# A change to a kernel

A Trainium2 kernel in raw Bass. Each change is traced through the code before it is run; then its result is given, and at the end why.

## The inputs

The reference program's inputs, by name, type and shape:

~~~text
L0_attn_x: float32 [4, 2048, 256]
L0_attn_c_attn_w: float32 [768, 256]
L0_attn_c_attn_b: float32 [768]
L0_attn_q2l_w: float32 [32, 16]
L0_attn_q2l_b: float32 [32]
L0_attn_kv2l_w: float32 [32, 16]
L0_attn_kv2l_b: float32 [32]
L0_attn_l2o_w: float32 [16, 32]
L0_attn_l2o_b: float32 [16]
L0_attn_wqk_w: float32 [32, 32]
L0_attn_wqk_b: float32 [32]
L0_attn_cproj_w: float32 [256, 256]
L0_attn_cproj_b: float32 [256]
L0_ffn_rw1: float32 [256, 1024]
L0_ffn_rb1: float32 [1024]
L0_ffn_rw2: float32 [1024, 8]
L0_ffn_rb2: float32 [8]
L0_ffn_ew1: float32 [8, 256, 1024]
L0_ffn_eb1: float32 [8, 1024]
L0_ffn_ew2: float32 [8, 1024, 256]
L0_ffn_eb2: float32 [8, 256]
~~~

## The kernel

This version passes the check below. Parts that the changes do not touch are left out, as marked.

~~~python
from contextlib import ExitStack
import numpy as np
import concourse.bass as bass
from concourse import mybir
F32 = mybir.dt.float32
F32R = mybir.dt.float32r
BF16 = mybir.dt.bfloat16
U32 = mybir.dt.uint32
ALU = mybir.AluOpType
ACT = mybir.ActivationFunctionType
AX = mybir.AxisListType
P = 128
B, T, C = 4, 2048, 256
N = B * T
H, HD, L = 16, 16, 32
HG = P // L
G = H // HG
CH = 512
NC = T // CH
TT = CH // P
KC = C // P
# ... lines 22 to 34 left out
    def sem(self, name):
        return self.ctx.enter_context(self.nc.semaphore(f"{self.stage}_{name}"))
def project_heads(nc, a, d):
# ... lines 38 to 40 left out
    with ExitStack() as ctx:
        s = Scope(nc, ctx, "proj")
        sb, ps, sem = s.sb, s.ps, s.sem
# ... lines 44 to 82 left out
        consts_in = sem("consts_in")
        filled = sem("filled")
        folded = sem("folded")
# ... lines 86 to 110 left out
        loads = [
# ... lines 112 to 139 left out
        def _(pool):
            def load(chunk, buf):
                pool.dma_start(xt[:, buf], xt_src[chunk]).then_inc(xt_in[buf], 16)
            def low_x(c):
# ... lines 144 to 151 left out
                if more:
                    pool.wait_ge(x_split, chunks(c, 1, 1))
                    load(nxt, buf)
# ... lines 155 to 161 left out
            load(0, 0)
            load(1, 1)
# ... lines 164 to 166 left out
        def _(sp):
            for dst, src in loads:
                sp.dma_start(dst, src).then_inc(consts_in, 16)
# ... lines 170 to 192 left out
        def _(pe):
            pe.wait_ge(consts_in, 16 * len(loads))
# ... lines 195 to 199 left out
            last.then_inc(folded, 1)
            nc.tensor.matmul(fin_q[:, 0:G], fold_q[:], b_cq[:], start=True, stop=True)
            nc.tensor.matmul(fin_q[:, G:2 * G], fold_k[:], b_ck[:], start=True, stop=True)
            nc.tensor.matmul(fin_k[:, 0:P], rot[:, 0], wqk[:], start=True, stop=True).then_inc(folded, 1)
# ... lines 204 to 247 left out
        def _(act):
# ... lines 249 to 274 left out
            act.wait_ge(consts_in, 16 * len(loads))
# ... lines 276 to 281 left out
        def _(dve):
# ... lines 283 to 286 left out
            dve.wait_ge(consts_in, 16 * len(loads))
            dve.wait_ge(folded, 2)
# ... lines 289 to 292 left out
            for high, _, src in split:
                nc.vector.tensor_copy(high, src).then_inc(high_weights, 1)
            nc.vector.tensor_copy(rot_r[:], rot[:, 1]).then_inc(weights_ready, 1)
            for i, (high, low, src) in enumerate(split):
                dve.wait_ge(high_weights, i + 1)
                nc.vector.tensor_tensor(low, src, high.bitcast(F32), ALU.subtract).then_inc(weights_ready, 1)
            nc.vector.tensor_scalar(b_q[:], fin_q[:, 0:G], b_small[:, 0:1], None, ALU.add).then_inc(weights_ready, 1)
            nc.vector.tensor_scalar(b_k[:], fin_q[:, G:2 * G], b_small[:, 1:2], None, ALU.add).then_inc(weights_ready, 1)
            dve.wait_ge(filled, 3)
            dve.wait_ge(weights_ready, WEIGHTS)
            def rope(c):
# ... lines 304 to 307 left out
                for i, (x, bias, table, dst) in enumerate(outs):
# ... lines 309 to 312 left out
                    nc.vector.scalar_tensor_tensor(dst, lat[par][x][:], bias[:, g:g + 1], table[:, at],
                                                   ALU.add, ALU.mult).then_inc(roped, 1)
            def finish(c):
# ... lines 316 to 318 left out
                nc.vector.tensor_tensor(k_full[:, par], fin_k[:], k_cos[:, c[1] % OPS], ALU.add).then_inc(k_full_done, 1)
# ... lines 320 to 326 left out
            def values(c):
                buf = c[1] // G % 2
                for pair in range(2):
                    dve.wait_ge(v_ready, chunks(c, 2, pair + 1))
                    dve.wait_ge(v_out[buf], chunks(c, 16 * G, FREE, bufs=2))
                    for t in range(2):
                        last = nc.vector.tensor_tensor(
                            v_tok[:, buf, 2 * pair + t, :, 0:HD],
                            v_ps[pair][:, t, :].rearrange("p (h e) -> p h e", e=HD),
                            b_v[:].rearrange("p (h e) -> p h e", e=HD), ALU.add)
# ... lines 337 to 350 left out
KS = [(p, c, kt) for p in range(2) for c in range(NC) for kt in range(TT * (c + 1))]
KSG = len(KS) // 2
MU = [(c, j, t, kb) for c in range(NC) for j in range(HG) for t in range(TT) for kb in range(c + 1)]
MUG = len(MU)
PER_STEP = MUG // KSG
LEAD = 5 * HG * TT
CHUNK_END = [TT * (c + 1) * (c + 2) // 2 for c in range(NC)]
MU_END = [HG * TT * (c + 1) * (c + 2) // 2 for c in range(NC)]
def maxima_ending(k):
    done = LEAD + PER_STEP * (k + 1)
# ... lines 361 to 364 left out
def attend(nc, a, d):
    ITS = SLOTS // 2
    NK = len(KS)
    with ExitStack() as ctx:
        s = Scope(nc, ctx, "att")
        sb, ps, sem = s.sb, s.ps, s.sem
# ... lines 371 to 385 left out
        score_ps = [ps(f"score{i}", [P, CH]) for i in range(3)]
# ... lines 387 to 389 left out
        consts_in = sem("consts_in")
# ... lines 391 to 400 left out
        exped = sem("exped")
# ... lines 402 to 411 left out
        loads = [(mask_f[:], a["mask"]), (ident[:], a["ident"])]
# ... lines 413 to 415 left out
        def misc_uses():
            out = []
            for k in range(NK):
# ... lines 419 to 423 left out
            if maxima_ending(NK - 1) is not None:
                out.append(("max", maxima_ending(NK - 1)))
# ... lines 426 to 432 left out
        def max_bank(u):
            return (u - LEAD) % 3
        uses = misc_uses()
        assert len(uses) == MISC_BODY, uses
        def first_of_chunk(k):
            return KS[k][2] == 0
        def chunk_step(k):
            return NC * KS[k][0] + KS[k][1]
        def last_step(n):
            return (n // NC) * KSG + CHUNK_END[n % NC]
        def load(sp, slot, par, c):
            for dst, f in ((q_st[0:L, c], 0), (q_st[L:2 * L, c], 0), (q_st[2 * L:3 * L, c], 1),
                           (k_st[0:L, par, c], 2), (k_st[L:2 * L, par, c], 3), (k_st[2 * L:3 * L, par, c], 2)):
                sp.dma_start(dst.bitcast(F32), qk_src[slot, c, f]).then_inc(loaded[c], 16)
            sp.dma_start(v_st[:, par, c], d["v"][slot, c]).then_inc(loaded[c], 16)
        def put_shift(sp, m):
            for row, src in ((3 * L, max_high), (3 * L + 1, max_low)):
                sp.dma_start(q_st[row:row + 1, m % NC].rearrange("p j (t n) -> p (j t) n", n=P).bitcast(F32),
                             src[:, m % 2].bitcast(F32)).then_inc(shift_in[m % 2], 16)
        @block.sync
        def _(sp):
            for dst, src in loads:
                sp.dma_start(dst, src).then_inc(consts_in, 16)
            for c in range(NC):
                load(sp, 0, 0, c)
# ... lines 458 to 460 left out
            with sp.Fori(0, B) as b, sp.Fori(0, G // 2) as gp:
# ... lines 462 to 464 left out
                for k in range(NK + 1):
                    n = chunk_step(k - 1) if k else None
                    if k and (k == NK or first_of_chunk(k)):
                        sp.wait_ge(weighted, it * NK + k)
                        load(sp, slot[n // NC + 1], (n // NC + 1) % 2, n % NC)
                    m = maxima_ending(k - 1) if k else None
                    if m is not None:
                        sp.wait_ge(max_split, it * (2 * NC) + (m + 1 + FREE))
                        put_shift(sp, m)
                    n = 2 * NC - 1 if k == NK else sums_at(k)
                    if n is not None:
                        sp.wait_ge(y_done, it * (2 * NC) + (n + 1 + FREE))
                        sp.dma_start(d["y"][b, n % NC, :, :, bass.ds(cols[n // NC], HG * HD)],
                                     y[:, n % 2].rearrange("p t j e -> p t (j e)")).then_inc(y_out[n % 2], 16)
            for i in range(2):
                sp.wait_ge(y_out[i], 16 * ITS * NC + FREE)
            for c in range(NC):
                sp.wait_ge(loaded[c], 112 * (SLOTS + 1))
            for i in range(2):
                sp.wait_ge(shift_in[i], 32 * (ITS * NC + 1))
        @block.tensor
        def _(pe):
            def max_unit(base, u, wait_free=True):
                group, r = divmod(u, MUG)
                c, j, t, kb = MU[r]
                par = group % 2
                if r == 0 or MU[r - 1][0] != c:
                    pe.wait_ge(loaded[c], base * (2 * 112) + 112 * (group + 1))
                if wait_free:
                    pe.wait_ge(unit_reduced, base * (2 * MUG) + (u - 1 if (u - LEAD) % (2 * MUG) < 2 else u - 2))
                width = CH if kb < c else (t + 1) * P
                out = max_ps[max_bank(u)]
                last = nc.tensor.matmul(out[:, 0:width], q_st[0:3 * L, c, j, t * P:(t + 1) * P],
                                        k_st[0:3 * L, par, kb, j, 0:width], start=True, stop=(kb < c))
                if kb == c:
                    last = nc.tensor.matmul(out[:, width - P:width], ident_b[:], mask[:], start=False, stop=True)
                last.then_inc(unit_scored, 1)
            def misc_free(it, use):
                before = [what for what, _ in uses[:max(use - MISC_HEAD, 0)]]
                if use:
                    pe.wait_ge(max_split, it * (2 * NC) + ((min(use, MISC_HEAD) + before.count("max")) + FREE))
                if use >= MISC_HEAD:
                    pe.wait_ge(y_done, it * (2 * NC) + (before.count("sum") + FREE))
            def transpose_max(it, m, use):
                pe.wait_ge(max_combined, it * (2 * NC) + (m + 1))
                misc_free(it, use)
                nc.tensor.transpose(misc[0:HG * TT, 0:P], neg_max[:, m % 2], ident[:]).then_inc(misc_ready, 1)
            def turn_sums(it, n, use):
                pe.wait_ge(acc_read, it * (2 * NC) + (n + 1))
                misc_free(it, use)
                for t in range(TT):
                    last = nc.tensor.transpose(misc[:, t * P:(t + 1) * P], y_raw[:, n % 2, t * P:(t + 1) * P], ident[:])
# ... lines 517 to 532 stand in the diff
                p, c, kt = KS[k]
                diag = kt >= TT * c
                pe.wait_ge(exped, exps_through(HG * (k + 1)))
                if diag:
                    before = (NC * p + c) * TT + (kt - TT * c)
                    pe.wait_ge(masked, it * (2 * NC * TT) + (before + 1))
                if kt == 0 and k:
                    pe.wait_ge(acc_read, it * (2 * NC) + (NC * p + c))
                q0 = max(kt - TT * c, 0) * P
                for j in range(HG):
                    last = nc.tensor.matmul(acc[j * L:(j + 1) * L, q0:CH], v_st[:, p, kt // TT, kt % TT, j * L:(j + 1) * L],
                                            probs[:, k % 4, j, q0:CH], start=(kt == 0), stop=(kt == TT * (c + 1) - 1),
                                            skip_group_check=True)
                last.then_inc(weighted, 1)
            pe.wait_ge(consts_in, 16 * len(loads))
            pe.wait_ge(ones_set, 3)
            for u in range(LEAD):
                max_unit(0, u, wait_free=(u >= 2))
# ... lines 551 to 570 stand in the diff
                if maxima_ending(NK - 1) is not None:
# ... lines 572 to 577 stand in the diff
                act.wait_ge(weighted, it * NK + last_step(n))
                act.wait_ge(y_done, it * (2 * NC) + (max(n - 1, 0) + FREE))
                nc.scalar.activation(y_raw[:, n % 2], acc[:], ACT.Copy).then_inc(acc_read, 1)
            with act.Fori(0, ITS) as it:
                for k in range(NK):
                    p, c, kt = KS[k]
                    q0 = max(kt - TT * c, 0) * P
                    if k >= 4:
                        act.wait_ge(weighted, it * NK + (k - 3))
                    for j in range(HG):
                        act.wait_ge(scored, it * (HG * NK) + (HG * k + j + 1))
                        nc.scalar.activation(probs[:, k % 4, j, q0:CH], score_ps[(HG * k + j) % 3][:, q0:CH],
                                             ACT.Exp).then_inc(exped, 1)
                    if k and first_of_chunk(k):
                        read_acc(it, chunk_step(k) - 1)
                read_acc(it, 2 * NC - 1)
        @block.gpsimd
        def _(pool):
            zero = pool.to_reg(0.0)
            with pool.Fori(0, ITS) as it:
                for k in range(NK):
                    p, c, kt = KS[k]
                    if kt < TT * c:
                        continue
                    q0 = (kt - TT * c) * P
                    pool.wait_ge(exped, it * (HG * NK) + HG * (k + 1))
                    pool.sem_inc(edge_due, 1)
                    edge = probs[:, k % 4, :, q0:q0 + P]
                    nc.gpsimd.affine_select(out=edge, in_=edge, pattern=[[0, HG], [1, P]], compare_op=ALU.is_ge,
                                            fill=zero, base=0, channel_multiplier=-1).then_inc(masked, 1)
        @block.vector
        def _(dve):
            nc.vector.memset(k_st[3 * L:3 * L + 2].bitcast(F32), 1.0).then_inc(ones_set, 1)
            dve.wait_ge(consts_in, 16 * len(loads))
            nc.vector.tensor_copy(mask[:], mask_f[:]).then_inc(ones_set, 1)
            nc.vector.tensor_copy(ident_b[:], ident[:]).then_inc(ones_set, 1)
            def reduce_unit(base, u):
                r = u % MUG
                c, j, t, kb = MU[r]
                m = NC * (u // MUG) + c
                width = CH if kb < c else (t + 1) * P
                dve.wait_ge(unit_scored, base * (2 * MUG) + (u + 1))
                nc.vector.tensor_reduce(partial_max[:, m % 2, j * TT + t, kb:kb + 1], max_ps[max_bank(u)][:, 0:width],
                                        AX.X, ALU.max).then_inc(unit_reduced, 1)
            def combine_max(base, m, units):
                dve.wait_ge(unit_reduced, base * (2 * MUG) + units)
# ... lines 624 to 642 left out
            for u in range(LEAD):
# ... lines 644 to 648 left out
            with dve.Fori(0, ITS) as it:
                use = 0
                for k in range(NK):
                    for i in range(PER_STEP):
                        reduce_unit(it, LEAD + PER_STEP * k + i)
# ... lines 654 to 659 left out
                    if maxima_ending(k) is not None:
                        combine_max(it, maxima_ending(k), LEAD + PER_STEP * (k + 1))
                if maxima_ending(NK - 1) is not None:
                    split_max(it, maxima_ending(NK - 1), MISC_HEAD + use)
# ... lines 664 to 666 left out
SUBS = 2
DROPPED = 65536
def mix_and_route(nc, a, d, keep_on_chip):
# ... lines 670 to 673 left out
    with ExitStack() as ctx:
        s = Scope(nc, ctx, "mix")
        sb, ps, sem = s.sb, s.ps, s.sem
# ... lines 677 to 681 left out
        cproj_b = sb("cproj_b", [P, C])
# ... lines 683 to 689 left out
        fold8 = sb("fold8", [P, E])
        before_f = sb("before_f", [P, P])
        before = sb("before", [P, P], BF16)
        ones_b = sb("ones_b", [P, P], BF16)
        rev = sb("rev", [P, E])
        head_map = sb("head_map", [64, 64])
        bias_col = sb("bias_col", [64, P])
        ones = sb("ones", [64, P])
        w_out = sb("w_out", [P, KC, C])
        b_out = sb("b_out", [P, C])
        eps = sb("eps", [P, 1])
        zero_rows = sb("zero_rows", [P, 2048])
        yr = sb("yr", [P, SUBS, TT, C])
        yt = sb("yt", [P, KC, CH])
        xr = sb("xr", [P, SUBS, TT, C])
        xb = sb("xb", [P, SUBS, TT, C])
        z = sb("z", [P, SUBS, TT, C])
        x1 = sb("x1", [P, ROUND, TT, C])
        stats = sb("stats", [P, SUBS, TT, 6])
        moments = sb("moments", [P, SUBS, TT, 2])
        std = sb("std", [P, SUBS, TT])
        rstd = sb("rstd", [P, SUBS, TT])
        shift = sb("shift", [P, SUBS, TT])
        x1t_high = sb("x1t_high", [P, KC, CH], F32R)
        x1t_low = sb("x1t_low", [P, KC, CH], F32R)
        hid = sb("hid", [P, MC, CH])
        l2 = sb("l2", [P, CH])
        logits = sb("logits", [P, TT, E])
        rest = sb("rest", [P, TT, E])
        top = sb("top", [P, 2, TT])
        cand = sb("cand", [P, 2, TT, E])
        rank = sb("rank", [P, 2, TT])
        hot = sb("hot", [P, 2, TT, E])
        hot_b = sb("hot_b", [P, SUBS, TT, E], BF16)
        seen = sb("seen", [P, E])
        seen_add = sb("seen_add", [P, E])
        seen_b = sb("seen_b", [P, SUBS, E], BF16)
        at_pos = sb("at_pos", [P, 2, TT, E])
        pos = sb("pos", [P, 2 * TT])
        fits = sb("fits", [P, 2 * TT])
        slot = sb("slot", [P, 2 * TT])
        off = sb("off", [P, 2 * TT])
        clipped = sb("clipped", [P, 2 * TT])
        scatter_idx = sb("scatter_idx", [P, SUBS, 2 * TT], U32)
        mix_ps = [ps(f"mix{i}", [P, 2, C]) for i in range(2)]
        xt_ps = [ps(f"xt{i}", [P, CH]) for i in range(2)]
# ... lines 736 to 741 stand in the diff
        disp_zeroed = sem("disp_zeroed")
        chunk_in = [sem(f"chunk_in{i}") for i in range(SUBS)]
        biased = sem("biased")
        mixed = sem("mixed")
        z_done = sem("z_done")
        stats_done = sem("stats_done")
        moments_done = sem("moments_done")
        aggr_due = sem("aggr_due")
        std_done = sem("std_done")
        rstd_done = sem("rstd_done")
        norm_ready = sem("norm_ready")
        x1_done = sem("x1_done")
        turned = sem("turned")
        high_done = sem("high_done")
        rw1_split = sem("rw1_split")
        turned_copied = sem("turned_copied")
        x1t_split = sem("x1t_split")
        hid_ready = sem("hid_ready")
        hid_done = sem("hid_done")
        l2_ready = sem("l2_ready")
        l2_copied = sem("l2_copied")
        logits_ready = sem("logits_ready")
        step_done = sem("step_done")
        hot_done = sem("hot_done")
        pos_ready = sem("pos_ready")
        pos_read = sem("pos_read")
        slots_done = sem("slots_done")
        scatter_due = sem("scatter_due")
        scattered = [sem(f"scattered{i}") for i in range(ROUND)]
        rows_free = sem("rows_free")
        x1_out = [sem(f"x1_out{i}") for i in range(ROUND)]
        for free in (z_done, turned_copied, l2_copied, pos_read, *x1_out, hid_ready, logits_ready, x1_done,
                     hid_done, mixed, x1t_split):
            nc.sync.sem_inc(free, FREE)
        nc.sync.sem_inc(rows_free, ROUND)
        block = ctx.enter_context(nc.Block())
        loads = [
            (l2o[:], a["l2o"]), (kv2l[:], a["kv2l"]), (kv2l_b[:], a["kv2l_b"]), (l2o_b[:], a["l2o_b"]),
            (cproj[:], a["cproj_t"].rearrange("(g r) n -> r g n", r=64)), (cproj_b[:], a["cproj_b"]),
            (rw1[:], a["rw1"].rearrange("(k p) n -> p k n", p=P)), (rb1[:], a["rb1"]),
# ... lines 782 to 787 stand in the diff
        x_src = a["x"].rearrange("(i t p) c -> i p t c", p=P, t=TT)
        def after(c, k):
            return c[0], c[1] + k
        def count(c, per, plus=0, bufs=1):
            body, r = c
            return body * (ROUND // bufs * per) + (r // bufs * per + plus)
        def run_steps(engine, step):
            step((0, 0))
            with engine.Fori(0, BODIES) as it:
                for r in range(1, ROUND + 1):
                    step((it, r))
            for c in range(BODIES * ROUND + 1, NCH):
                step((0, c))
        def is_first(c):
            return isinstance(c[0], int) and c[1] == 0
        def is_last(c, ahead):
            return isinstance(c[0], int) and c[1] + ahead >= NCH
        @block.sync
        def _(sp):
            def load(chunk, buf):
                sp.dma_start(yr[:, buf], d["y"].rearrange("b c p t n -> (b c) p t n")[chunk]).then_inc(chunk_in[buf], 16)
                sp.dma_start(xr[:, buf], x_src[chunk]).then_inc(chunk_in[buf], 16)
            def store(c, chunk):
# ... lines 811 to 820 stand in the diff
            sp.wait_ge(turned, KC)
            sp.wait_ge(biased, 1)
            load(2, 0)
            store((0, 0), 0)
            def step(c):
                chunk = {k: c[0] * ROUND + (c[1] + k) for k in (1, 3)}
                if not isinstance(c[0], int):
                    chunk = {k: sp.snap(v) for k, v in chunk.items()}
                if not is_last(c, 3):
                    sp.wait_ge(turned, count(c, 2 * KC, 3 * KC))
                    sp.wait_ge(biased, count(c, 1, 2))
                    load(chunk[3], (c[1] + 3) % SUBS)
                if not is_last(c, 1):
                    store(after(c, 1), chunk[1])
                if not is_first(c):
                    done = after(c, -1)
                    sp.wait_ge(scattered[done[1] % ROUND], count(done, 16 * 2 * TT, 16 * 2 * TT, bufs=ROUND))
                    sp.sem_inc(rows_free, 1)
            run_steps(sp, step)
            for i in range(ROUND):
                sp.wait_ge(x1_out[i], 16 * NCH // ROUND + FREE)
        @block.gpsimd
        def _(pool):
            pool.memset(eps[:], EPS).then_inc(set_up, 1)
            pool.memset(ones[:], 1.0).then_inc(set_up, 1)
            pool.memset(seen[:], 0.0).then_inc(set_up, 1)
# ... lines 847 to 853 stand in the diff
                pool.wait_ge(chunk_in[sub], count(c, 32, 32, bufs=SUBS))
                if c[1] >= SUBS:
                    pool.wait_ge(z_done, count(c, 2, 2 - 2 * SUBS + FREE))
                nc.gpsimd.tensor_tensor(xb[:, sub], xr[:, sub], b_out[:].unsqueeze(1).broadcast_to([P, TT, C]),
                                        ALU.add).then_inc(biased, 1)
            def scatter(c):
                pool.wait_ge(slots_done, count(c, 1, 1))
                pool.sem_inc(scatter_due, 1)
                pool.wait_ge(disp_zeroed, 16 * E)
                for kt in range(2 * TT):
                    pool.indirect_dma_start(
                        d["disp"], bass.IndirectOffsetOnAxis(ap=scatter_idx[:, c[1] % SUBS, kt:kt + 1], axis=0),
                        x1[:, c[1] % ROUND, kt % TT, :], None, bounds_check=last_slot, oob_is_err=False,
                    ).then_inc(scattered[c[1] % ROUND], 16)
            def step(c):
                if not is_first(c):
                    scatter(after(c, -1))
                if not is_last(c, 2):
                    bias(after(c, 2))
            bias((0, 0))
            bias((0, 1))
            run_steps(pool, step)
            scatter((0, NCH - 1))
            for i in range(ROUND):
# ... lines 878 to 884 stand in the diff
            pe.wait_ge(folded, 3)
            for g in range(G):
                half = 64 * (g % 2)
                nc.tensor.matmul(mix_ps[1][half:half + 64, g // 2, :], head_map[:], cproj[:, g], start=True, stop=True)
            for g in range(G):
# ... lines 890 to 895 stand in the diff
                    for t in range(TT):
                        last = nc.tensor.transpose(xt_ps[k][:, t * P:(t + 1) * P], source(t)[:, k * P:(k + 1) * P], ident[:])
                    last.then_inc(turned, 1)
            def turn_x1(c):
                pe.wait_ge(x1_done, count(c, TT, TT + FREE))
                turn(lambda t: x1[:, c[1] % ROUND, t], lambda k: pe.wait_ge(turned_copied, count(c, KC, k + 1 + FREE)))
            def turn_y(c):
                pe.wait_ge(chunk_in[c[1] % SUBS], count(c, 32, 32, bufs=SUBS))
                turn(lambda t: yr[:, c[1] % SUBS, t], lambda k: None if is_first(c) else
                     pe.wait_ge(x1t_split, count(c, KC, k + 1 - KC + FREE)))
            def mix(c):
                pe.wait_ge(turned_copied, count(c, KC, KC + FREE))
                for i in range(2):
                    if not is_first(c):
                        pe.wait_ge(z_done, count(c, 2, i - 1 + FREE))
                    for t in range(2):
                        for k in range(KC):
                            last = nc.tensor.matmul(mix_ps[i][:, t, :], yt[:, k, (2 * i + t) * P:(2 * i + t + 1) * P],
                                                    w_out[:, k], start=(k == 0), stop=(k == KC - 1))
                    last.then_inc(mixed, 1)
            def router(c, m):
                if m == 0:
                    pe.wait_ge(x1t_split, count(c, 2, 2 + FREE))
                if not is_first(c) or m >= 2:
                    pe.wait_ge(hid_done, count(c, MC, m - 1 + FREE))
                terms = [(w, x, k) for k in range(KC) for w, x in ((rw1_high, x1t_high), (rw1_high, x1t_low), (rw1_low, x1t_high))]
                for i, (w, x, k) in enumerate(terms):
                    last = nc.tensor.matmul(hid_ps[m % 2][:], w[:, k, m * P:(m + 1) * P], x[:, k, :],
                                            start=(i == 0), stop=(i == len(terms) - 1))
                last.then_inc(hid_ready, 1)
            def router_out(c):
                pe.wait_ge(hid_done, count(c, MC, MC + FREE))
                pe.wait_ge(l2_copied, count(c, 1, FREE))
                for m in range(MC):
                    j = m % HG
                    last = nc.tensor.matmul(l2_ps[j * L:(j + 1) * L, :], rw2[:, m, :], hid[:, m, :],
                                            start=(m < HG), stop=(m >= HG), skip_group_check=True)
                last.then_inc(l2_ready, 1)
                pe.wait_ge(l2_copied, count(c, 1, 1 + FREE))
                pe.wait_ge(pos_read, count(c, 1, FREE))
                for t in range(TT):
                    last = nc.tensor.matmul(small[:, 0, t, :], l2[:, t * P:(t + 1) * P], fold8[:], start=True, stop=True)
                last.then_inc(logits_ready, 1)
            def positions(c):
                pe.wait_ge(hot_done, count(c, 1, 1))
                for t in range(TT):
                    nc.tensor.matmul(small[:, 1, t, :], before[:], hot_b[:, c[1] % SUBS, t, :], start=True, stop=False)
                    for t0 in range(t):
                        nc.tensor.matmul(small[:, 1, t, :], ones_b[:], hot_b[:, c[1] % SUBS, t0, :], start=False, stop=False)
                    last = nc.tensor.matmul(small[:, 1, t, :], ones_b[:], seen_b[:, c[1] % SUBS, :], start=False, stop=True)
                last.then_inc(pos_ready, 1)
            def step(c):
                ahead = not is_last(c, 1)
                turn_x1(c)
                if ahead:
                    turn_y(after(c, 1))
                for m in range(MC):
                    router(c, m)
                    if m == 1 and ahead:
                        mix(after(c, 1))
                    if m == 1 and not is_first(c):
                        positions(after(c, -1))
                router_out(c)
            turn_y((0, 0))
            mix((0, 0))
            run_steps(pe, step)
            positions((0, NCH - 1))
# ... lines 963 to 969 stand in the diff
                nc.scalar.activation(std[:, c[1] % SUBS], moments[:, c[1] % SUBS, :, 1], ACT.Sqrt,
                                     bias=eps[:]).then_inc(std_done, 1)
            def norm(c, tiles):
                sub, buf = c[1] % SUBS, c[1] % ROUND
                act.wait_ge(norm_ready, count(c, 1, 1))
                act.wait_ge(rows_free, count(c, 1, 1))
                act.wait_ge(x1_out[buf], count(c, 16, FREE, bufs=ROUND))
                for t in tiles:
                    nc.scalar.activation(x1[:, buf, t], z[:, sub, t], ACT.Identity, bias=shift[:, sub, t:t + 1],
                                         scale=rstd[:, sub, t:t + 1]).then_inc(x1_done, 1)
            def copy_y(c):
                for k in range(KC):
                    act.wait_ge(turned, count(c, 2 * KC, k + 1))
                    if not is_first(c):
                        act.wait_ge(mixed, count(c, 2, FREE))
                    nc.scalar.activation(yt[:, k], xt_ps[k][:], ACT.Copy).then_inc(turned_copied, 1)
            def step(c):
                ahead = not is_last(c, 1)
                for k in range(KC):
                    act.wait_ge(turned, count(c, 2 * KC, KC + k + 1))
                    act.wait_ge(hid_ready, count(c, MC, FREE))
                    nc.scalar.activation(x1t_high[:, k], xt_ps[k][:], ACT.Copy).then_inc(high_done, 1)
                if ahead:
                    copy_y(after(c, 1))
                for m in range(MC):
                    act.wait_ge(hid_ready, count(c, MC, m + 1 + FREE))
                    nc.scalar.activation(hid[:, m], hid_ps[m % 2][:], ACT.Relu, bias=rb1[:, m:m + 1]).then_inc(hid_done, 1)
                    if m == 4 and ahead:
                        deviation(after(c, 1))
                    if m >= 5 and ahead:
                        norm(after(c, 1), range(m - 5, TT if m == MC - 1 else m - 4))
                act.wait_ge(l2_ready, count(c, 1, 1))
                act.wait_ge(logits_ready, count(c, 1, FREE))
                nc.scalar.activation(l2[:], l2_ps[:], ACT.Copy).then_inc(l2_copied, 1)
            copy_y((0, 0))
            deviation((0, 0))
            norm((0, 0), range(TT))
            run_steps(act, step)
        @block.vector
# ... lines 1009 to 1022 stand in the diff
                for k in range(KC):
                    dve.wait_ge(high_done, count(c, KC, k + 1))
                    nc.vector.tensor_tensor(x1t_low[:, k], xt_ps[k][:], x1t_high[:, k].bitcast(F32),
                                            ALU.subtract).then_inc(x1t_split, 1)
            def moments_of(c):
                sub = c[1] % SUBS
                for i in range(2):
                    dve.wait_ge(mixed, count(c, 2, i + 1 + FREE))
                    dve.wait_ge(biased, count(c, 1, 1))
                    if c[1] >= SUBS:
                        dve.wait_ge(x1_done, count(c, TT, TT - TT * SUBS + FREE))
                    nc.vector.tensor_tensor(z[:, sub, 2 * i:2 * i + 2], mix_ps[i][:], xb[:, sub, 2 * i:2 * i + 2],
                                            ALU.add).then_inc(z_done, 1)
                for t in range(TT):
                    if t % 2 == 0:
                        dve.wait_ge(z_done, count(c, 2, t // 2 + 1 + FREE))
                    nc.vector.bn_stats(stats[:, sub, t], z[:, sub, t]).then_inc(stats_done, 1)
                for t in range(TT):
                    dve.wait_ge(stats_done, count(c, TT, t + 1))
                    dve.sem_inc(aggr_due, 1)
                    nc.vector.bn_aggr(moments[:, sub, t], stats[:, sub, t]).then_inc(moments_done, 1)
                dve.wait_ge(std_done, count(c, 1, 1))
                nc.vector.reciprocal(rstd[:, sub], std[:, sub]).then_inc(rstd_done, 1)
                dve.wait_ge(rstd_done, count(c, 1, 1))
                nc.vector.scalar_tensor_tensor(shift[:, sub], moments[:, sub, :, 0], -1.0, rstd[:, sub],
                                               ALU.mult, ALU.mult).then_inc(norm_ready, 1)
            STEPS = 22
            def chained(c, first, steps):
                for i, issue in enumerate(steps):
                    issue().then_inc(step_done, 1)
                    dve.wait_ge(step_done, count(c, STEPS, first + i + 1))
                return len(steps)
            rev_b = rev[:].unsqueeze(1).broadcast_to([P, TT, E])
            def wide(ap):
                return ap.unsqueeze(2).broadcast_to([P, TT, E])
            def choose(c):
                dve.wait_ge(logits_ready, count(c, 1, 1 + FREE))
                v = nc.vector
                sub, ci = c[1] % SUBS, c[0] * ROUND + c[1]
                n = chained(c, 0, [lambda: v.tensor_tensor(logits[:], small[:, 0], rb2[:], ALU.add)])
                for k, vals in enumerate((logits, rest)):
                    n += chained(c, n, [
                        lambda: v.tensor_reduce(top[:, k], vals[:], AX.X, ALU.max),
                        lambda: v.tensor_tensor(cand[:, k], vals[:], wide(top[:, k]), ALU.is_equal),
                        lambda: v.tensor_tensor(cand[:, k], cand[:, k], rev_b, ALU.mult),
                        lambda: v.tensor_reduce(rank[:, k], cand[:, k], AX.X, ALU.max),
                        lambda: v.tensor_tensor(hot[:, k], wide(rank[:, k]), rev_b, ALU.is_equal),
                    ])
                    if k == 0:
                        n += chained(c, n, [
                            lambda: v.scalar_tensor_tensor(rest[:], hot[:, 0], -3.0e38, logits[:], ALU.mult, ALU.add)])
# ... lines 1074 to 1076 left out
                nc.vector.tensor_tensor(hot_b[:, sub], hot[:, 0], hot[:, 1], ALU.add).then_inc(hot_done, 1)
                dve.wait_ge(hot_done, count(c, 1, 1))
                n += chained(c, n, [
                    lambda: v.tensor_reduce(seen_add[:], hot_b[:, sub].rearrange("p t e -> p e t"), AX.X, ALU.add),
                    lambda: v.tensor_tensor(seen[:], seen[:], seen_add[:], ALU.add)])
                return n
            def place(c, n):
# ... lines 1084 to 1091 left out
                n += chained(c, n, [
                    lambda: v.tensor_reduce(pos[:], at_pos[:].rearrange("p k t e -> p (k t) e"), AX.X, ALU.add),
                    lambda: v.tensor_scalar(fits[:], pos[:], float(CAP), None, ALU.is_lt),
                    lambda: v.tensor_scalar(off[:], fits[:], -float(DROPPED), float(DROPPED + E * CAP), ALU.mult, ALU.add),
                    lambda: v.scalar_tensor_tensor(slot[:], flat, -float(CAP), pos[:], ALU.mult, ALU.add)])
                dve.wait_ge(rows_free, count(c, 1, ROUND - 1))
                n += chained(c, n, [
                    lambda: v.tensor_tensor(scatter_idx[:, sub], slot[:], off[:], ALU.add),
                    lambda: v.tensor_scalar(clipped[:], pos[:], float(CAP - 1), float(E * CAP), ALU.min, ALU.add)])
                v.tensor_copy(kept[:, ci], fits[:])
                v.scalar_tensor_tensor(gather_idx[:, ci], flat, -float(CAP), clipped[:], ALU.mult, ALU.add).then_inc(slots_done, 1)
# ... lines 1103 to 1114 left out
def experts(nc, a, d):
    ITS = E // SUBS
    HALVES = SUBS * CAP // CH
    with ExitStack() as ctx:
        s = Scope(nc, ctx, "exp")
        sb, ps, sem = s.sb, s.ps, s.sem
# ... lines 1121 to 1136 left out
        xt_ps = [ps(f"xt{i}", [P, CH]) for i in range(KC)]
# ... lines 1138 to 1164 left out
        def _(sp):
            def load_rows(h, q):
                sp.dma_start(rows[:, q], rows_src[h]).then_inc(rows_in[q], 16)
            def load_weights(e, sub):
                for dst, src in ((w1[:, sub], a["ew1"][e].rearrange("(k p) n -> p k n", p=P)),
                                 (w2[:, sub], a["ew2"][e].rearrange("(m p) n -> p m n", p=P))):
                    sp.dma_start(dst, src).then_inc(w_in[sub], 16)
            def load_biases(e, sub):
                for dst, src in ((b1[:, sub], a["eb1"][e]), (b2[:, sub], a["eb2"][e])):
                    sp.dma_start(dst, src).then_inc(b_in[sub], 16)
# ... lines 1175 to 1200 left out
        def _(pe):
            pe.wait_ge(ident_in, 16)
            def turn(it, q):
                pe.wait_ge(rows_in[q % HALVES], it * 16 + 16 * (q // HALVES + 1))
                for k in range(KC):
                    pe.wait_ge(turned_copied, it * (KC * HALVES) + ((KC * q + max(k - 1, 0) if q or k else 0) + FREE))
                    for t in range(TT):
                        last = nc.tensor.transpose(xt_ps[k][:, t * P:(t + 1) * P], rows[:, q % HALVES, t, k * P:(k + 1) * P], ident[:])
# ... lines 1209 to 1244 left out
        def _(act):
# ... lines 1246 to 1251 left out
            def rows_of(it, q):
                for k in range(KC):
                    act.wait_ge(turned, it * (KC * HALVES) + (KC * q + k + 1))
                    act.wait_ge(hid_ready, it * (MC * HALVES) + (max(MC * (q - 1), 0) + FREE))
                    nc.scalar.activation(rows_high[:, q % 2, k], xt_ps[k][:], ACT.Copy).then_inc(rows_high_done, 1)
# ... lines 1257 to 1274 left out
        def _(dve):
# ... lines 1276 to 1280 left out
            def rows_of(it, q):
                for k in range(KC):
                    dve.wait_ge(rows_high_done, it * (KC * HALVES) + (KC * q + k + 1))
                    nc.vector.tensor_tensor(rows_low[:, q % 2, k], xt_ps[k][:], rows_high[:, q % 2, k].bitcast(F32),
                                            ALU.subtract).then_inc(turned_copied, 1)
            def add_bias(it, q):
# ... lines 1287 to 1289 left out
                for i in range(2):
                    dve.wait_ge(eo_ready, it * (2 * HALVES) + (2 * q + i + 1 + FREE))
                    nc.vector.tensor_tensor(eo[:, q % 2, 2 * i:2 * i + 2], eo_ps[i][:],
                                            b2[:, q // 2].unsqueeze(1).broadcast_to([P, 2, C]), ALU.add).then_inc(eo_done, 1)
# ... lines 1294 to 1307 left out
def combine(nc, a, d, keep_on_chip, out):
# ... lines 1309 to 1311 left out
    with ExitStack() as ctx:
        s = Scope(nc, ctx, "fin")
        sb, sem = s.sb, s.sem
# ... lines 1315 to 1353 left out
        def _(pool):
            pool.memset(eps[:], EPS).then_inc(set_up, 1)
            for ci in range(NCH):
                if ci >= SUBS:
                    pool.wait_ge(z_done, TT * (ci - 1))
                for kt in range(2 * TT):
                    pool.indirect_dma_start(
                        eo[:, ci % SUBS, kt, :], None, d["eo"],
                        bass.IndirectOffsetOnAxis(ap=gather_idx[:, ci, kt:kt + 1], axis=0),
                    ).then_inc(gathered[ci % SUBS], 16)
        @block.sync
        def _(sp):
            def load(ci, sub):
                sp.dma_start(x1[:, sub].rearrange("p t c -> p (t c)"), d["x1"][ci]).then_inc(x1_in[sub], 16)
            def body(it, ci, ahead):
                for sub in range(SUBS):
                    if ahead is not None:
                        sp.wait_ge(half_done, it * (SUBS * TT) + TT * (sub + 1))
                        load(ahead[sub], sub)
                    sp.wait_ge(result_done, it * (SUBS * TT) + (TT * (sub + 1) + FREE))
                    sp.dma_start(out_dst[ci[sub]], result[:, sub]).then_inc(stored[sub], 16)
            for sub in range(SUBS):
                load(sub, sub)
# ... lines 1377 to 1396 left out
        def _(dve):
# ... lines 1398 to 1400 left out
            nc.vector.tensor_scalar(total[:], ratio[:], 1.0, None, ALU.add).then_inc(weights, 1)
# ... lines 1402 to 1409 left out
            with dve.Fori(0, ITS) as it:
                for sub in range(SUBS):
# ... lines 1412 to 1416 left out
                    for t in range(TT):
                        nc.vector.scalar_tensor_tensor(half_z[:, sub, t], eo[:, sub, t], w_here[:, sub, t:t + 1], x1[:, sub, t],
                                                       ALU.mult, ALU.add).then_inc(half_done, 1)
                    for t in range(TT):
                        dve.wait_ge(half_done, it * (SUBS * TT) + (TT * sub + t + 1))
                        nc.vector.scalar_tensor_tensor(z[:, sub, t], eo[:, sub, TT + t], w_here[:, sub, TT + t:TT + t + 1],
                                                       half_z[:, sub, t], ALU.mult, ALU.add).then_inc(z_done, 1)
# ... lines 1424 to 1453 left out
def laid_out(w):
# ... lines 1455 to 1460 left out
    return {
# ... lines 1462 to 1477 left out
        "cproj_b": np.tile(w["L0_attn_cproj_b"], (P, 1)),
# ... lines 1479 to 1519 left out
~~~

## The check

Each version is built for the chip and then run in the instruction-level simulator with its race detector on. The run must end, and the outputs must be finite and agree with the reference within bounds. A version can fail by a data race, a semaphore race, a deadlock, NaN or inf, wrong values, a read of memory that it has not written, or a refusal by the build. The simulator fills memory that was never written with NaN and refuses most reads of bytes that still belong to an earlier tile.

## Change 1, to the kernel above

~~~diff
--- before.py
+++ after.py
@@ -517,16 +517,16 @@
                 last.then_inc(misc_ready, 1)
             def exps_through(h):
                 return exps_next + (h - HG * NK)
-            def score(it, k, j):
-                p, c, kt = KS[k]
-                n = NC * p + c
+            def score(it, k, j, exps_through=exps_through):
+                p, c, kt = KS[k % NK]
+                n = NC * p + c + 2 * NC * (k // NK)
                 h = HG * k + j
                 if kt == 0 and j == 0:
                     pe.wait_ge(shift_in[n % 2], it * (32 * NC) + 32 * (n // 2 + 1))
                 if h >= 3:
-                    pe.wait_ge(exped, exps_through(h - 2))
+                    pe.wait_ge(exped, exps_through(h - 1 if k == NK and j < 2 else h - 2))
                 q0 = max(kt - TT * c, 0) * P
-                nc.tensor.matmul(score_ps[h % 3][:, q0:CH],
+                nc.tensor.matmul(score_ps[h % (HG * NK) % 3][:, q0:CH],
                                  k_st[:, p, kt // TT, j, (kt % TT) * P:(kt % TT + 1) * P],
                                  q_st[:, c, j, q0:CH], start=True, stop=True).then_inc(scored, 1)
             def weigh(it, k):
@@ -551,20 +551,24 @@
                 if u + 1 in MU_END:
                     m = MU_END.index(u + 1)
                     transpose_max(0, m, m)
+            for j in range(HG):
+                score(0, 0, j, exps_through=lambda h: h)
             with pe.Fori(0, ITS) as it:
                 use = 0
                 exps_next = pe.snap((it + 1) * (HG * NK))
-                for j in range(HG):
-                    score(it, 0, j)
                 for k in range(NK):
                     for j in range(HG):
-                        if k + 1 < NK:
+                        if k < NK - 1 or j < HG - 1:
                             score(it, k + 1, j)
-                        max_unit(it, LEAD + PER_STEP * k + j)
+                        if k < NK - 1:
+                            max_unit(it, LEAD + PER_STEP * k + j)
                     if k and maxima_ending(k - 1) is not None:
                         transpose_max(it, maxima_ending(k - 1), MISC_HEAD + use)
                         use += 1
                     weigh(it, k)
+                    if k == NK - 1:
+                        for j in range(HG):
+                            max_unit(it, LEAD + PER_STEP * k + j)
                     if sums_at(k) is not None:
                         turn_sums(it, sums_at(k), MISC_HEAD + use)
                         use += 1
@@ -572,6 +576,7 @@
                     transpose_max(it, maxima_ending(NK - 1), MISC_HEAD + use)
                     use += 1
                 turn_sums(it, 2 * NC - 1, MISC_HEAD + use)
+                score(it, NK, HG - 1)
         @block.scalar
         def _(act):
             def read_acc(it, n):
@@ -736,6 +741,7 @@
         hid_ps = [ps(f"hid{i}", [P, CH]) for i in range(2)]
         l2_ps = ps("l2", [P, CH])
         small = ps("small", [P, 2, TT, E])
+        fold_in = sem("fold_in")
         consts_in = sem("consts_in")
         set_up = sem("set_up")
         folded = sem("folded")
@@ -782,6 +788,7 @@
             (rw2[:, :, 0:E], a["rw2"].rearrange("(m p) n -> p m n", p=P)), (rb2[:], a["rb2"]), (ident[:], a["ident"]),
             (fold8[:], a["fold8"]), (before_f[:], a["before"]), (rev[:], a["rev"]),
         ]
+        FOLD_LOADS = 6
         SET_UP = 7
         FOLDED = 8
         disp_rows = d["disp"].rearrange("(i p r) c -> i p (r c)", p=P, r=8)
@@ -811,10 +818,12 @@
                 sp.wait_ge(x1_done, count(c, TT, TT + FREE))
                 buf = c[1] % ROUND
                 sp.dma_start(d["x1"][chunk], x1[:, buf].rearrange("p t c -> p (t c)")).then_inc(x1_out[buf], 16)
-            for c in range(SUBS):
-                load(c, c)
-            for dst, src in loads:
+            for dst, src in loads[:FOLD_LOADS]:
+                sp.dma_start(dst, src).then_inc(fold_in, 16)
+            load(0, 0)
+            for dst, src in loads[FOLD_LOADS:]:
                 sp.dma_start(dst, src).then_inc(consts_in, 16)
+            load(1, 1)
             sp.wait_ge(set_up, SET_UP)
             for i in range(E):
                 sp.dma_start(disp_rows[i], zero_rows[:]).then_inc(disp_zeroed, 16)
@@ -847,7 +856,7 @@
             pool.memset(seen_b[:], 0.0).then_inc(set_up, 1)
             pool.memset(zero_rows[:], 0.0).then_inc(set_up, 1)
             pool.memset(ones_b[:], 1.0).then_inc(set_up, 1)
-            pool.wait_ge(folded, FOLDED)
+            pool.wait_ge(folded, FOLDED - 2)
             last_slot = pool.to_reg(E * CAP - 1)
             def bias(c):
                 sub = c[1] % SUBS
@@ -878,7 +887,7 @@
                 pool.wait_ge(scattered[i], 16 * 2 * TT * NCH // ROUND)
         @block.tensor
         def _(pe):
-            pe.wait_ge(consts_in, 16 * len(loads))
+            pe.wait_ge(fold_in, 16 * FOLD_LOADS)
             pe.wait_ge(set_up, SET_UP)
             nc.tensor.matmul(mix_ps[0][0:64, 0, 0:64], l2o[:], kv2l[:], start=True, stop=True)
             nc.tensor.matmul(mix_ps[0][0:64, 0, 64:65], l2o[:], kv2l_b[:], start=True, stop=True).then_inc(folded, 1)
@@ -890,6 +899,7 @@
                 last = nc.tensor.matmul(xt_ps[0][:, 0:C], bias_col[:], cproj[:, g], start=(g == 0), stop=(g == G - 1))
             last.then_inc(folded, 1)
             pe.wait_ge(folded, FOLDED)
+            pe.wait_ge(consts_in, 16 * (len(loads) - FOLD_LOADS))
             def turn(source, wait_free):
                 for k in range(KC):
                     wait_free(k)
@@ -963,7 +973,7 @@
         @block.scalar
         def _(act):
             act.wait_ge(set_up, SET_UP)
-            act.wait_ge(consts_in, 16 * len(loads))
+            act.wait_ge(consts_in, 16 * (len(loads) - FOLD_LOADS))
             nc.scalar.activation(rw1_high[:], rw1[:], ACT.Copy).then_inc(rw1_split, 1)
             def deviation(c):
                 act.wait_ge(moments_done, count(c, TT, TT))
@@ -1009,14 +1019,15 @@
         def _(dve):
             nc.vector.memset(rw2[:, :, E:L], 0.0).then_inc(set_up, 1)
             dve.wait_ge(set_up, SET_UP)
-            dve.wait_ge(consts_in, 16 * len(loads))
+            dve.wait_ge(fold_in, 16 * FOLD_LOADS)
             dve.wait_ge(folded, 1)
             nc.vector.tensor_copy(head_map[:], mix_ps[0][0:64, 0, 0:64]).then_inc(folded, 1)
             nc.vector.tensor_scalar(bias_col[:], ones[:], mix_ps[0][0:64, 0, 64:65], l2o_b[:], ALU.mult, ALU.add).then_inc(folded, 1)
             dve.wait_ge(folded, 4)
             nc.vector.tensor_copy(w_out[:], mix_ps[1][:]).then_inc(folded, 1)
+            nc.vector.tensor_tensor(b_out[:], xt_ps[0][:, 0:C], cproj_b[:], ALU.add).then_inc(folded, 1)
+            dve.wait_ge(consts_in, 16 * (len(loads) - FOLD_LOADS))
             nc.vector.tensor_copy(before[:], before_f[:]).then_inc(folded, 1)
-            nc.vector.tensor_tensor(b_out[:], xt_ps[0][:, 0:C], cproj_b[:], ALU.add).then_inc(folded, 1)
             dve.wait_ge(rw1_split, 1)
             nc.vector.tensor_tensor(rw1_low[:], rw1[:], rw1_high[:].bitcast(F32), ALU.subtract).then_inc(folded, 1)
             def split_x1(c):
~~~

### Trace

1. Hunks in order.
   - `score`: takes `exps_through` as a default argument, wraps `KS[k % NK]`, shifts `n` by `2 * NC` for k = NK, changes the `exped` wait and the `score_ps` index.
   - PE body: four scores of step 0 move ahead of the loop. Step k = NK is scored inside the body: j = 0..2 at k = NK-1, and j = 3 after the last `turn_sums`. The max units of the last step move behind `weigh`.
   - Mix: new semaphore `fold_in`; `FOLD_LOADS = 6` splits the loads between `fold_in` and `consts_in`; `load(0, 0)` and `load(1, 1)` move.
   - Mix: Pool waits `FOLDED - 2`; PE, Activation and Vector waits are split; `b_out` moves ahead of `before`.

2. Sizes. NC = 4, TT = 4, HG = 4. KS holds 2 * (4+8+12+16) = 80 entries, so NK = 80 and HG * NK = 320. MUG = 16 * 10 = 160, PER_STEP = 4, LEAD = 80. ITS is not printed as a number; `SLOTS // 2` is enough.

3. Do the `scored` increments still match the scalar waits? Before the loop there are 4. In a trip, k = 0..78 gives 79 * 4 = 316 (steps 1..79), k = 79 gives 3, and the tail gives 1, total 320. The scalar engine waits `it * (HG * NK) + (HG * k + j + 1)`. The first trip needs 1..320 and the PE supplies 4 + 316; the next trip needs 321 and up, supplied by the wrapped scores. The counts agree.

4. Which PSUM bank does each wrapped score use, and is it free?
   - h = 316..319 use banks 1, 2, 0, 1. The wrapped h = 320..323 use `h % 320 % 3` = 0, 1, 2, 0, which matches the reader's `(HG * k + j) % 3` at k = 0.
   - h = 320, bank 0, last read by exp 318: the wait is `exps_through(319)` = it*320 + 319, so exps 0..318 are done. Free.
   - h = 321, bank 1, last read by exp 319: `exps_through(320)`, enough.
   - h = 322, bank 2, last read by exp 317: `exps_through(320)`, enough.
   - h = 323, bank 0 again, last read by the exp of h = 320, which is exp 0 of the next trip. The wait is `exps_through(321)` = `exps_next + (321 - 320)` = (it+1)*320 + 1. The bank is protected.

5. The pre-loop scores: `lambda h: h` with h = 3 waits `exped >= 1`. The scalar loop's first exp needs only `scored >= 1`, and no `weighted` wait applies for k < 4. It is met.

6. Inputs of the wrapped step. For k = 80, n = 8, and the wait is `shift_in[0]` at it*128 + 32*5 = it*128 + 160, which equals the old (it+1)*128 + 32. Maximum m = 8 ends at unit 336, so 80 + 4(k+1) = 336 gives k = 63, and `put_shift` follows at sync step 64. Chunk 0 of the next slot is loaded once n = 4 ends, at sync step 44, and the m = 8 max units wait for `loaded[0]`. In the last trip the data exist too: the closing `loaded` wait counts `SLOTS + 1` loads. Inputs are present.

7. Can the tail wait of step 4 be met on a middle trip? The PE has finished `weigh(it, 79)` and `turn_sums`. The scalar engine finishes `read_acc(it, 7)`, whose `weighted` wait is it*80 + 80, enters trip it+1, and needs `scored` (it+1)*320 + 1, already given by the wrapped j = 0. It raises `exped` to (it+1)*320 + 1. The PE goes on. Middle trips run.

8. And on the last trip, it = ITS-1? The tail line `score(it, NK, HG - 1)` is unconditional, so it waits for `exped >= ITS*320 + 1`. The only printed increments of `exped` are in `with act.Fori(0, ITS) as it`, one per (k, j): ITS * 320 in all. After that loop the scalar block only leaves; its last line inside is `read_acc(it, 2 * NC - 1)`. The target is one higher than the total.

9. Could `exped` start above zero? Its setup lines are left out. But every other wait on it is exact: Pool waits `it * (HG * NK) + HG * (k + 1)` and `weigh` uses `exps_through(HG * (k + 1))`, with no `FREE` term, while this stage's pre-credited semaphores carry `+ FREE` in their waits. A credit of one would let those waits pass an exp early. So the start is zero and the PE stays at this wait. With 8 trips the figures would be 2561 wanted against 2560.

10. Does anything earlier in attention fail? Moving max units behind `weigh` at k = 79 keeps their order and count, and Vector's `reduce_unit` only waits for `unit_scored`. `weigh(79)` needs exps up to 320, which need scores 316..319, issued at k = 78. No cycle there. The `q_st` chunk 0 reload waits `weighted` at (it+1)*80 + 4, which follows all the wrapped scores on the in-order PE. Nothing races.

11. Mix, briefly. The six `fold_in` loads are l2o, kv2l, kv2l_b, l2o_b, cproj, cproj_b, which are all that the printed fold steps read from DRAM. `folded` runs 1 (PE), 2 and 3 (Vector), 4 (PE), 5 `w_out`, 6 `b_out`, 7 `before`, 8 `rw1_low`. Pool's 6 covers `b_out`, its only folded operand in `bias`. `ident` is covered by the PE's later `consts_in` wait. Both scalar and Vector wait for the second group before rw1 and before_f. This part closes.

12. Weighing: the mix changes and the bank rotation hold. The last wrapped score needs an exponential belonging to a trip that never comes, on every schedule. The forecast is a hang of the tensor engine at the end of the attention stage.

Verdict before the run: it deadlocks (chance of passing: 3 in 100).

### Result

The version deadlocked.

~~~text
DeadlockException: Deadlock detected!
simulate(): machine quiescent with 7 timeline(s) still parked — deadlock:
  The program has branches, so an instruction said to be still to come may never run.
  Core 0: PE is stuck at I-7399 (Matmult, kernel.py:529): att_exped (Sem141) is 2560 and must be >= 2561. Everything found on this core that adds to it has run; ACT I-8955 (Activation, kernel.py:594) is the last in program order.
  Core 0: PL is stuck at I-10799 (EventSemaphore, just before kernel.py:853): barrier_Pool_Activation_PE_DVE_SP_gather (Sem96) is 3 and must be >= 4. PE I-10792 (Drain) would add 1, but comes 4 instructions after I-7399, where PE is stuck; 12 more instructions would add to it.
  Core 0: SP is stuck at I-10797 (EventSemaphore): barrier_Pool_Activation_PE_DVE_SP_release (Sem97) is 0 and must be >= 1. PL I-10800 (EventSemaphore, just before kernel.py:853) would add 4, but comes 1 instruction after I-10799, where PL is stuck; 3 more instructions would add to it.
  Core 0: ACT is stuck at I-10791 (EventSemaphore, just before kernel.py:977): barrier_Pool_Activation_PE_DVE_SP_release (Sem97) is 0 and must be >= 1. PL I-10800 (EventSemaphore, just before kernel.py:853) would add 4, but comes 1 instruction after I-10799, where PL is stuck; 3 more instructions would add to it.
  ... the rest is left out
~~~

## Trying a fix

Step 8 found it: PE's `att_exped` wait for 2561 is the tail `score(it, NK, HG - 1)` of the last trip, while ACT's loop supplies 2560. A repair must defer that score to the trip whose exponential frees bank 0, so only three scores wrap.

~~~diff
--- before.py
+++ after.py
@@ -552,9 +552,10 @@
                     m = MU_END.index(u + 1)
                     transpose_max(0, m, m)
-            for j in range(HG):
+            for j in range(HG - 1):
                 score(0, 0, j, exps_through=lambda h: h)
             with pe.Fori(0, ITS) as it:
                 use = 0
                 exps_next = pe.snap((it + 1) * (HG * NK))
+                score(it, 0, HG - 1)
                 for k in range(NK):
                     for j in range(HG):
@@ -577,5 +578,4 @@
                     use += 1
                 turn_sums(it, 2 * NC - 1, MISC_HEAD + use)
-                score(it, NK, HG - 1)
         @block.scalar
         def _(act):
~~~

Three scores precede the loop; each trip adds 1 + 316 + 3 = 320, so the `scored` order is unchanged. The deferred score waits for `exped` at it*320 + 1, which the current trip supplies. The last trip leaves three unread scores, whose waits end at 2560. `probs[:, 0]` is safe because `weigh(it, 76)` precedes the wrapped scores. The chief risk is a fault in the mix stage that the deadlock hid, though its split waits recount correctly. Chance of passing: 88 in 100.

The patched version passed the check.

The run confirms that every wait in the patched version is met and its outputs agree; it was not run on a chip. The patch cures the fault: the fourth score waits for an exponential of its own trip. It gives up only issuing that score before the back edge; three still wrap. The try says that a repair must defer the score, but this is one repair of several: a last trip written out without the tail score would not make that wait either. No hunk was tested alone. The `lambda h: h` argument is left uncalled, and the check found no other place to mend.

## Why change 1 failed

The deciding rule comes from the code: a wait may not exceed all the increments its semaphore ever gets. Before the change each trip issued all four scores of its own step 0, so the fourth waited for the first exponential of that same trip, which the scalar loop always supplies.

A chip would hang too, since its semaphore would also stop short; the Trainium skill's "Debugging Trainium Hangs" lists unsatisfiable waits as a usual cause.

The trace in hindsight. The forecast was right. Step 8 decided it, setting `ITS*320 + 1` against ITS * 320 increments; steps 4 and 7 hold and show why earlier trips get through.

Step 9 inferred a zero start for `exped` because setup lines are left out; the reported 2560 agrees with that and with 8 trips. Step 6 used k = 63 for the maximum although part of `maxima_ending` is left out; the hang on the last trip and the pass of the patched version fit it. The mix changes of step 11 stay in the patched version, so its closure stands there; the failing run never brought PE that far. Step 1 counts Activation's wait among those that are split, but Activation now waits only for the second group of loads.

To carry over. When work for the next trip is moved into the end of a loop body, evaluate each of its waits on the last trip against all that its semaphore can receive without that wait having passed, credits and increments outside the partner engine's loop included, because middle trips can balance while the last asks for one more.
